# A change to a kernel

A Trainium2 kernel in raw Bass. Each change is traced through the code before it is run; then its result is given, and at the end why.

## The inputs

From the reference program:

~~~python
kernel_name = 'mk_decoder_preln_d2_seqx_r4_01ad80'
~~~

The reference program's inputs, by name, type and shape:

~~~text
x: float32 [2, 1024, 256]
ctx_768: float32 [2, 77, 192]
mask_BxS2_bf1: bool [2, 77]
L0_attn_w_qkv: float32 [768, 256]
L0_attn_w_proj: float32 [256, 256]
L0_xattn_Wq: float32 [256, 256]
L0_xattn_Wk: float32 [192, 256]
L0_xattn_Wv: float32 [192, 256]
L0_xattn_Wo: float32 [256, 256]
L0_ffn_Wg: float32 [256, 8]
L0_ffn_bg: float32 [8]
L0_ffn_We: float32 [8, 256, 256]
L0_ffn_be: float32 [8, 256]
L1_attn_Wi: float32 [256, 256]
L1_attn_bi: float32 [256]
L1_attn_Wh: float32 [256, 256]
L1_attn_bh: float32 [256]
L1_xattn_wq: float32 [256, 256]
L1_xattn_bq: float32 [256]
L1_xattn_wk: float32 [192, 256]
L1_xattn_bk: float32 [256]
L1_xattn_wv: float32 [192, 256]
L1_xattn_bv: float32 [256]
L1_xattn_wo: float32 [256, 256]
L1_xattn_bo: float32 [256]
L1_ffn_router_w: float32 [16, 256]
L1_ffn_correction_bias: float32 [16]
L1_ffn_gate_w: float32 [16, 256, 64]
L1_ffn_up_w: float32 [16, 256, 64]
L1_ffn_down_w: float32 [16, 64, 256]
L1_ffn_shared_gate_w: float32 [512, 256]
L1_ffn_shared_up_w: float32 [512, 256]
L1_ffn_shared_down_w: float32 [256, 512]
~~~

## The kernel

This version passes the check below. Parts that the changes do not touch are left out, as marked.

~~~python
from contextlib import ExitStack
import numpy as np
import concourse.bass as bass
from concourse import mybir
F32 = mybir.dt.float32
BF16 = mybir.dt.bfloat16
F16 = mybir.dt.float16
F32R = mybir.dt.float32r
U8 = mybir.dt.uint8
ALU = mybir.AluOpType
ACT = mybir.ActivationFunctionType
AX = mybir.AxisListType
P = 128
B, S, D = 2, 1024, 256
KD = D // P
NT = B * S // P
TC = 4
NC = NT // TC
CH = TC * P
H, DH = 16, 16
# ... lines 21 to 36 left out
class Prog:
    def __init__(self, nc, ctx):
        self.nc, self.ctx, self.stage = nc, ctx, ""
        self.sems = []
    def sb(self, name, shape, dt=F32, ctx=None):
        return (ctx or self.ctx).enter_context(self.nc.sbuf_tensor(self.stage + name, shape, dt))
    def sem(self, name):
        self.sems.append(self.nc.alloc_semaphore(name=name))
        return self.sems[-1]
# ... lines 46 to 53 left out
def constants(g, x):
# ... lines 55 to 63 left out
    g.x_in = [g.sem(f"x_in{c}") for c in range(NC)]
    zeroed, filled = g.sem("zeroed"), g.sem("filled")
    with nc.Block() as block:
        @block.sync
        def _(sp):
            xv = x.rearrange("(t p) d -> p t d", p=P)
            for c in range(NC):
# ... lines 71 to 97 left out
class ExpertWeights0:
    def __init__(self, g, ctx, a):
# ... lines 100 to 105 left out
        self.a, self.came, self.count = a, g.sem("experts0_came"), 16 * (3 + KD)
        self.split = g.sem("experts0_split")
# ... lines 108 to 123 left out
class RecurrenceWeights:
    def __init__(self, g, ctx, a):
# ... lines 126 to 128 left out
        self.nc, self.a, self.came, self.count = g.nc, a, g.sem("recurrence_came"), 16 * 4
# ... lines 130 to 135 left out
class ExpertWeights1:
# ... lines 137 to 141 left out
    def stage_in(self, g, ctx, a):
        self.whole = [g.sb(f"whole{i}", [P, KD, HID], ctx=ctx) for i in range(2)]
        self.a, self.came, self.split = a, g.sem("experts1_came"), g.sem("experts1_split")
# ... lines 145 to 156 left out
class NextStats:
    def __init__(self, g, n, updated, tile_of):
        self.g, self.updated, self.tile_of = g, updated, tile_of
        self.stats, self.meanvar, self.var_eps, self.rstd = (
            g.sem(f"s{n}_{x}") for x in ("stats", "meanvar", "var_eps", "rstd"))
# ... lines 162 to 169 left out
    def vector(self, v, i):
# ... lines 171 to 174 left out
        if i == NT - 1:
# ... lines 176 to 178 left out
            self.add_eps(v, NC - 1)
# ... lines 180 to 183 left out
        t = self.tile_of(TC * j)
        v.tensor_scalar(self.g.ve[:, t:t + TC], self.g.mv[:, t:t + TC, 1], EPS, None, ALU.add).then_inc(self.var_eps, 1)
    def gpsimd(self, pool):
        for j in range(NC):
            pool.wait_ge(self.var_eps, j + 1)
            t = self.tile_of(TC * j)
            pool.tensor_tensor(self.g.rs[:, t:t + TC], self.g.ve[:, t:t + TC], self.g.neg_half[:, 0:TC],
                               ALU.pow).then_inc(self.rstd, 1)
class Norm:
    def __init__(self, g, n, with_stats=False):
        self.g, self.with_stats = g, with_stats
        if with_stats:
            self.stats, self.meanvar, self.var_eps, self.rstd = (
                g.sem(f"n{n}_{x}") for x in ("stats", "meanvar", "var_eps", "rstd"))
        self.xn, self.turned, self.xnT = g.sem(f"n{n}_xn"), g.sem(f"n{n}_turned"), g.sem(f"n{n}_xnT")
    def normalise(self, v, t):
        g = self.g
        v.tensor_scalar(g.xn[:, t, :], g.x[:, t, :], g.mv[:, t, 0:1], g.rs[:, t:t + 1],
                        ALU.subtract, ALU.mult).then_inc(self.xn, 1)
    def vector(self, v, chunk_ready=None):
        g = self.g
        if not self.with_stats:
            for t in range(NT):
                self.normalise(v, t)
            return
        for c in range(NC + 1):
            if c < NC:
                chunk_ready(c)
                for t in range(TC * c, TC * c + TC):
                    v.bn_stats(g.bn[:, t, :], g.x[:, t, :]).then_inc(self.stats, 1)
                for t in range(TC * c, TC * c + TC):
                    v.wait_ge(self.stats, t + 1)
                    v.bn_aggr(g.mv[:, t, :], g.bn[:, t, :]).then_inc(self.meanvar, 1)
                v.wait_ge(self.meanvar, TC * (c + 1))
                v.tensor_scalar(g.ve[:, TC * c:TC * c + TC], g.mv[:, TC * c:TC * c + TC, 1], EPS, None,
                                ALU.add).then_inc(self.var_eps, 1)
            if c:
                v.wait_ge(self.rstd, c)
                for t in range(TC * (c - 1), TC * c):
                    self.normalise(v, t)
    def gpsimd(self, pool):
        g = self.g
        for c in range(NC if self.with_stats else 0):
            pool.wait_ge(self.var_eps, c + 1)
            pool.tensor_tensor(g.rs[:, TC * c:TC * c + TC], g.ve[:, TC * c:TC * c + TC],
                               g.neg_half[:, 0:TC], ALU.pow).then_inc(self.rstd, 1)
    def tensor(self, pe, c):
        g = self.g
        for t in range(TC * c, TC * c + TC):
            pe.wait_ge(self.xn, t + 1)
            if t >= 2:
                pe.wait_ge(self.xnT, t - 1)
            bank = (g.b4, g.b5)[t % 2]
            for k in range(KD):
                last = pe.transpose(bank[:, k * P:(k + 1) * P], g.xn[:, t, k * P:(k + 1) * P], g.ident[:])
            last.then_inc(self.turned, 1)
    def scalar(self, act, c):
        g = self.g
        for t in range(TC * c, TC * c + TC):
            act.wait_ge(self.turned, t + 1)
            bank = (g.b4, g.b5)[t % 2]
            act.activation(g.xnT[:, :, t * P:(t + 1) * P], bank[:, 0:KD * P].rearrange("p (k n) -> p k n", k=KD),
                           ACT.Copy).then_inc(self.xnT, 1)
def norm_buffers(g, ctx, over=None):
    g.xn = g.sb("xn", [P, NT, D], ctx=ctx) if over is None else over.rearrange("p (t d) -> p t d", d=D)
    g.xnT = g.sb("xnT", [P, KD, B * S], ctx=ctx)
def project(g, n, w, causal, st):
    g.stage = f"p{n}_"
    nc = g.nc
    with ExitStack() as ctx:
        after_rnn = n == 4
        norm_buffers(g, ctx, over=g.hist[:].rearrange("p k b t -> p (k b t)") if after_rnn else None)
        NM = 4 if causal else 2
        if causal:
            wqkv = g.sb("wqkv", [P, KD, 3 * D], ctx=ctx)
        else:
            wq = g.sb("wq", [P, KD, D], ctx=ctx)
            wk = g.sb("wk", [CK, 2, D], ctx=ctx)
            wv = g.sb("wv", [CK, 2, D], ctx=ctx)
            cT = g.sb("cT", [CK, 2, B * M2], ctx=ctx)
            bq = g.sb("bq", [P, KD], ctx=ctx)
            bk = g.sb("bk", [P, KD], ctx=ctx)
            bv = g.sb("bv", [P, D], ctx=ctx)
        parts = g.sb("parts", [P, 3, 3, CH], BF16, ctx=ctx)
        rest = g.sb("rest", [P, 3, CH], ctx=ctx)
        ln = Norm(g, n, with_stats=causal or after_rnn)
        w_in, made, part1, left, part2, part3, vmade, vcopied, ones = (g.sem(f"p{n}_{s}") for s in (
            "w_in", "made", "part1", "left", "part2", "part3", "vmade", "vcopied", "ones"))
        stored = [g.sem(f"p{n}_stored{r}") for r in range(3)]
        banks = [g.b0[:], g.b1[:], g.b2[:], g.b3[:]]
        jobs = [("x", c, m) for c in range(NC) for m in range(NM)]
        if not causal:
            jobs = [("c", 0, m) for m in range(KD)] + jobs
        if causal:
            loads = [(NM * 1, st.load_q, 0), (NM * 2, st.load_q, 1), (NM * 2, st.load_k, 0)]
        else:
            loads = [(KD + 1, st.load_k, 0), (KD + 1, st.load_k, 1)]
            loads += [(KD + NM * (c + 1), st.load_q, c) for c in range(2)]
        bias = not causal and w["bq"] is not None
        back, xup = g.sem(f"p{n}_back"), g.sem(f"p{n}_xup")
        def width(job):
            return CH if job[0] == "x" else B * M2
        with nc.Block() as block:
            @block.sync
            def _(sp):
                if causal:
                    sp.dma_start(wqkv[:], w["wqkv"].rearrange("(k p) n -> p k n", p=P)).then_inc(w_in, 16)
                else:
                    sp.dma_start(cT[:], w["ctxT"].rearrange("(k p) n -> p k n", p=CK)).then_inc(w_in, 16)
                    sp.dma_start(wk[:], w["wk"].rearrange("(k p) n -> p k n", p=CK)).then_inc(w_in, 16)
                    sp.dma_start(wv[:], w["wv"].rearrange("(k p) n -> p k n", p=CK)).then_inc(w_in, 16)
                    sp.dma_start(wq[:], w["wq"].rearrange("(k p) n -> p k n", p=P)).then_inc(w_in, 16)
                    if bias:
                        with nc.allow_non_contiguous_dma("256 biases"):
                            sp.dma_start(bq[:], w["bq"].rearrange("(k p) -> p k", p=P)).then_inc(w_in, 16)
                            sp.dma_start(bk[:], w["bk"].rearrange("(k p) -> p k", p=P)).then_inc(w_in, 16)
                        sp.dma_start(bv[:], w["bv"].partition_broadcast(P)).then_inc(w_in, 16)
                st.load_rows(g, sp)
                for i, job in enumerate(jobs):
                    sp.wait_ge(part3, i + 1)
                    N = width(job)
                    if job[0] == "x":
                        row, scr = (job[2] % KD) * P, (g.q_scr if job[2] < KD else g.k_scr)
                        dst = scr[:, row:row + P, CH * job[1]:CH * job[1] + N]
                    else:
                        dst = g.kc_scr[:, job[2] * P:(job[2] + 1) * P, :]
                    sp.dma_start(dst.rearrange("a p n -> p a n"), parts[:, i % 3, :, 0:N]).then_inc(stored[i % 3], 16)
                    for at, load, x in loads:
                        if at == i:
                            for r in range(3):
                                sp.wait_ge(stored[r], 16 * ((i - 1 - r) // 3 + 1))
                            load(g, sp, x)
                for r in range(3):
                    sp.wait_ge(stored[r], 16 * ((len(jobs) - r + 2) // 3))
            n_w = 1 if causal else (7 if bias else 4)
            @block.tensor
            def _(pe):
                pe.wait_ge(w_in, 16 * n_w)
                if after_rnn:
                    for t in range(NT):
                        if t >= 2:
                            pe.wait_ge(xup, t - 1)
                        for k in range(KD):
                            last = pe.transpose((g.b6, g.b7)[t % 2][:, k * P:(k + 1) * P],
                                                g.hist[:, k, t // (NT // B), P * (t % (NT // B)):P * (t % (NT // B)) + P],
                                                g.ident[:])
                        last.then_inc(back, 1)
                    pe.wait_ge(xup, NT)
                for i, job in enumerate(jobs):
                    if job[0] == "x" and job[2] == 0:
                        ln.tensor(pe, job[1])
                        pe.wait_ge(ln.xnT, TC * (job[1] + 1))
                    if i >= 4:
                        pe.wait_ge(left, i - 3)
                    out = banks[i % 4][:, 0:width(job)]
                    if job[0] == "x":
                        c, m = job[1], job[2]
                        wt = wqkv if causal else wq
                        acc(pe, out, [(wt[:, k, m * P:(m + 1) * P], g.xnT[:, k, CH * c:CH * c + CH])
                                      for k in range(KD)]).then_inc(made, 1)
                    else:
                        m = job[2]
                        acc(pe, out, [(wk[:, k, m * P:(m + 1) * P], cT[:, k, :]) for k in range(2)]).then_inc(made, 1)
                    if causal and job[2] == NM - 1:
                        for t in range(TC * job[1], TC * job[1] + TC):
                            if t >= 2:
                                pe.wait_ge(vcopied, t - 1)
                            acc(pe, (g.b6, g.b7)[t % 2][:, 0:D],
                                [(g.xnT[:, k, t * P:(t + 1) * P], wqkv[:, k, 2 * D:3 * D])
                                 for k in range(KD)]).then_inc(vmade, 1)
                    if not causal and i < B:
                        acc(pe, (g.b6, g.b7)[i][0:M2, 0:D], [(cT[:, k, M2 * i:M2 * i + M2], wv[:, k, :])
                                                            for k in range(2)]).then_inc(vmade, 1)
            @block.scalar
            def _(act):
                nv = 0
                for i, job in enumerate(jobs):
                    if job[0] == "x" and job[2] == 0:
                        ln.scalar(act, job[1])
                    N = width(job)
                    act.wait_ge(made, i + 1)
                    if i >= 3:
                        act.wait_ge(stored[i % 3], 16 * (i // 3))
                    out, src = parts[:, i % 3, 0, 0:N], banks[i % 4][:, 0:N]
                    if bias:
                        if i == 0:
                            act.wait_ge(w_in, 16 * n_w)
                        col = job[2]
                        act.activation(out, src, ACT.Identity,
                                       bias=(bq if job[0] == "x" else bk)[:, col:col + 1]).then_inc(part1, 1)
                    else:
                        act.activation(out, src, ACT.Copy).then_inc(part1, 1)
                    if causal and job[2] == NM - 1:
                        for t in range(TC * job[1], TC * job[1] + TC):
                            act.wait_ge(vmade, t + 1)
                            if t == 0:
                                act.wait_ge(ones, 1)
                            act.activation(g.va[:, t, :, 0:DH],
                                           (g.b6, g.b7)[t % 2][:, 0:D].rearrange("p (h d) -> p h d", d=DH),
                                           ACT.Copy).then_inc(vcopied, 1)
                    if not causal and i < B:
                        act.wait_ge(vmade, i + 1)
                        act.wait_ge(ones, 1)
                        act.activation(g.vc[0:M2, i, :, 0:DH],
                                       (g.b6, g.b7)[i][0:M2, 0:D].rearrange("p (h d) -> p h d", d=DH),
                                       ACT.Copy).then_inc(vcopied, 1)
            @block.vector
            def _(v):
                def chunk_ready(c):
                    if causal:
                        v.wait_ge(g.x_in[c], 16)
                    if after_rnn:
                        for t in range(TC * c, TC * c + TC):
                            v.wait_ge(xup, t + 1)
                def jobs_of(c):
                    for i, job in enumerate(jobs):
                        if (job[1] if job[0] == "x" else -1) != c:
                            continue
                        N = width(job)
                        v.wait_ge(part1, i + 1)
                        if i >= 3:
                            v.wait_ge(part3, i - 2)
                        src, p1, r = banks[i % 4][:, 0:N], parts[:, i % 3, 0, 0:N], rest[:, i % 3, 0:N]
                        if bias:
                            b = (bq if job[0] == "x" else bk)[:, job[2]:job[2] + 1]
                            v.scalar_tensor_tensor(out=r, in0=src, scalar=b, in1=p1, op0=ALU.add,
                                                   op1=ALU.subtract).then_inc(left, 1)
                        else:
                            v.tensor_tensor(r, src, p1, ALU.subtract).then_inc(left, 1)
                        v.wait_ge(left, i + 1)
                        v.tensor_copy(parts[:, i % 3, 1, 0:N], r).then_inc(part2, 1)
                if after_rnn:
                    for t in range(NT):
                        v.wait_ge(back, t + 1)
                        v.tensor_tensor(g.x[:, t, :], (g.b6, g.b7)[t % 2][:, 0:D], g.x[:, t, :],
                                        ALU.add).then_inc(xup, 1)
                if bias:
                    v.wait_ge(w_in, 16 * n_w)
                if not ln.with_stats:
                    ln.vector(v)
                jobs_of(-1)
                if bias:
                    for b in range(B):
                        v.wait_ge(vcopied, B)
                        vb = g.vc[0:M2, b, :, 0:DH]
                        v.tensor_tensor(vb, vb, bv[0:M2, :].rearrange("p (h d) -> p h d", d=DH), ALU.add)
                if ln.with_stats:
                    ln.vector(v, chunk_ready)
                for c in range(NC):
                    jobs_of(c)
                    if c == 1 and st.mask is not None:
                        st.mask_keys(v)
            @block.gpsimd
            def _(pool):
                order = [("n", None), ("s", None)] + [("j", i) for i in range(len(jobs))]
                if not causal:
                    order = [("s", None), ("j", 0), ("j", 1), ("n", None)] + [("j", i) for i in range(2, len(jobs))]
                for what, i in order:
                    if what == "n":
                        ln.gpsimd(pool)
                        continue
                    if what == "s":
                        st.set_rows(pool)
                        pool.memset(g.va[:, :, :, DH:QD] if causal else g.vc[:, :, :, DH:QD], 1.0).then_inc(ones, 1)
                        continue
                    N = width(jobs[i])
                    r, p2, p3 = rest[:, i % 3, 0:N], parts[:, i % 3, 1, 0:N], parts[:, i % 3, 2, 0:N]
                    pool.wait_ge(part2, i + 1)
                    pool.tensor_tensor(p3, r, p2, ALU.subtract).then_inc(part3, 1)
class Stacks:
    def __init__(self, g, n, causal, mask, ctx):
        self.causal, self.mask = causal, mask
        self.first_rows = self.r_max = R_EXTRA
        self.rows = self.r_max + 3
        self.ks = g.sb("ks", [P, B, H, S if causal else M2], BF16, ctx=ctx)
        self.ring = 2 if causal else NC
        self.qs = g.sb("qs", [P, self.ring, H, CH], BF16, ctx=ctx)
        self.ones = g.sb("ones", [P, CH], BF16, ctx=ctx)
        self.k_in = [g.sem(f"k{n}_in{b}") for b in range(B)]
        self.q_in = [g.sem(f"q{n}_in{r}") for r in range(self.ring)]
        self.ones_set, self.rows_in = g.sem(f"k{n}_ones_set"), g.sem(f"k{n}_rows_in")
        self.n_rows = 16 * B * (S // CH if causal else 1)
        if mask is not None:
            self.row8 = g.sb("row8", [P, B * M2], U8, ctx=ctx)
            self.row = g.sb("row", [P, B * M2], ctx=ctx)
            self.row_neg = g.sb("row_neg", [1, B, HG, M2], BF16, ctx=ctx)
            self.col8 = g.sb("col8", [M2, B], U8, ctx=ctx)
            self.col_neg = g.sb("col_neg", [M2, B], ctx=ctx)
            self.mask_in, self.mask_set, self.k_masked = (
                g.sem(f"k{n}_{x}") for x in ("mask_in", "mask_set", "k_masked"))
    def load_rows(self, g, sp):
        if self.mask is not None:
            sp.dma_start(self.row8[:], self.mask.partition_broadcast(P)).then_inc(self.mask_in, 16)
            with g.nc.allow_non_contiguous_dma("77 flags"):
                sp.dma_start(self.col8[:], self.mask.rearrange("(b m) -> m b", b=B)).then_inc(self.mask_in, 16)
        N = CH if self.causal else M2
        sp.wait_ge(self.ones_set, 1)
        src = self.ones[self.r_max:self.rows, 0:N].unsqueeze(1).broadcast_to([3, H, N])
        for b in range(B):
            for half in range(S // CH if self.causal else 1):
                sp.dma_start(self.ks[self.r_max:self.rows, b, :, N * half:N * half + N], src
                             ).then_inc(self.rows_in, 16)
    def set_rows(self, pool):
        pool.memset(self.ones[:], 1.0).then_inc(self.ones_set, 1)
        if self.mask is not None:
            pool.wait_ge(self.mask_in, 32)
            pool.tensor_copy(self.row[:], self.row8[:]).then_inc(self.mask_set, 1)
            pool.tensor_copy(self.col_neg[:], self.col8[:]).then_inc(self.mask_set, 1)
            pool.wait_ge(self.mask_set, 2)
            pool.tensor_scalar(self.row_neg[:], self.row[0:1, :].rearrange("p (b t) -> p b t", b=B).unsqueeze(2)
                               .broadcast_to([1, B, HG, M2]), 1.0, BIG, ALU.subtract, ALU.mult
                               ).then_inc(self.mask_set, 1)
            pool.tensor_scalar(self.col_neg[:], self.col_neg[:], 1.0, BIG * SCALE, ALU.subtract, ALU.mult
                               ).then_inc(self.mask_set, 1)
    def mask_keys(self, v):
        v.wait_ge(self.mask_set, 1)
        for b in range(B):
            v.wait_ge(self.k_in[b], 16 * len(COMBOS))
            kk = self.ks[0:R_EXTRA, b]
            v.tensor_tensor(kk, kk, self.row[0:R_EXTRA, M2 * b:M2 * b + M2].unsqueeze(1)
                            .broadcast_to([R_EXTRA, H, M2]), ALU.mult).then_inc(self.k_masked, 1)
    def load_q(self, g, sp, c, slot=None):
        slot = c if slot is None else slot
        for r, (qp, _) in enumerate(COMBOS):
            sp.dma_start(self.qs[DH * r:DH * r + DH, slot, :, :],
                         g.q_scr[qp, :, CH * c:CH * c + CH].rearrange("(h d) t -> d h t", d=DH)
                         ).then_inc(self.q_in[slot], 16)
    def load_k(self, g, sp, b):
        scr, N = (g.k_scr, S) if self.causal else (g.kc_scr, M2)
        for r, (_, kp) in enumerate(COMBOS):
            sp.dma_start(self.ks[DH * r:DH * r + DH, b, :, :],
                         scr[kp, :, N * b:N * b + N].rearrange("(h d) t -> d h t", d=DH)).then_inc(self.k_in[b], 16)
BEGIN, END = 12, 20
AHEAD = 0.5
def attention_order(causal, first, first_of, steps, steps_of):
    order, later = [], []
    ahead = len(first_of[1]) * AHEAD if causal else 0
    lead = 1 if causal else 2
    if not causal:
        order += [("first", i) for i in first_of[0]] + [("max", 0), ("turn", 0)]
    for p in range(-1, NC):
        a = first_of[p + lead] if p + lead < NC else []
        b = steps_of[p] if p >= 0 else []
        slots = 5 * max(1, len(b))
        begin, end = (BEGIN if p >= 1 else 0, slots - END) if causal and b else (0, max(1, slots - 10))
        todo = [i for i in a if ("first", i) not in order]
        total = sum(first[i][4] + 64 for i in todo)
        done = 0
        for j in range(slots):
            while todo and j >= begin and done < total * (j + 1 - begin) / (end - begin):
# ... lines 534 to 558 left out
    u = NG * NC - 1
# ... lines 560 to 563 left out
def attention(g, n, causal, st, w=None, following=None):
# ... lines 565 to 567 left out
    chunks = [0, 1, 3, 2] if causal else list(range(NC))
# ... lines 569 to 583 left out
    first_of = [[i for i, it in enumerate(first) if it[0] == p] for p in range(NC)]
    steps_of = [[i for i, step in enumerate(steps) if step[0] // NG == p] for p in range(NC)]
# ... lines 586 to 591 left out
    with ExitStack() as ctx:
# ... lines 593 to 606 left out
        s = {k: g.sem(f"a{n}_{k}") for k in names}
        stats = NextStats(g, n, s["xup"], lambda i: TC * chunks[i // TC] + i % TC)
        m_in = [g.sem(f"a{n}_m_in{r}") for r in range(2)]
# ... lines 610 to 625 left out
        with nc.Block() as block:
            @block.sync
            def _(sp):
# ... lines 629 to 638 left out
                for what, i, *h in order:
# ... lines 640 to 645 left out
                    if what == "scores" and h[0] == HG - 1 and ends_unit(i) and steps[i][0] % NG == NG - 1:
                        p = steps[i][0] // NG
                        if p + st.ring < NC:
# ... lines 649 to 669 left out
            def _(pe):
                def first_pass(i):
                    p, qt, h, half, N = first[i]
# ... lines 673 to 682 left out
                    if causal:
                        diag = CH * half + N == P * (TC * (c % 2) + qt + 1)
                        last = pe.matmul(bank[:, 0:N], qs[0:st.first_rows, slot, h, P * qt:P * qt + P],
                                         ks[0:st.first_rows, c // 2, h, CH * half:CH * half + N],
                                         start=True, stop=not diag)
                        if diag:
                            last = pe.matmul(bank[:, N - P:N], g.identb[:], g.mask_qk[:], start=False, stop=True)
# ... lines 690 to 810 left out
            def _(v):
                for what, i, *_ in order:
                    if what == "first":
                        p, qt, h, half, N = first[i]
                        bank = first_banks[i % n_first]
                        v.wait_ge(s["s1"], i + 1)
                        if causal:
                            v.tensor_reduce(mxp[:, p % 2, qt, h, half:half + 1], bank[:, 0:N], AX.X,
                                            ALU.max).then_inc(s["max"], 1)
                        else:
                            if qt == 0 and h == 0 and p >= 2:
                                v.wait_ge(s["nmT"], p - 1)
                            v.tensor_reduce(nm[:, p % 2, qt, HG * h:HG * h + HG],
                                            bank[:, 0:N].rearrange("p (h t) -> p h t", h=HG),
# ... lines 825 to 875 left out
def linear_experts(g, n, w, following):
    g.stage = f"f{n}_"
    nc = g.nc
    with ExitStack() as ctx:
# ... lines 880 to 883 left out
        x_hi, x_lo = g.sem(f"f{n}_x_hi"), g.sem(f"f{n}_x_lo")
# ... lines 885 to 891 left out
        ln = Norm(g, n)
        gmade, chain, gexp, shifted, wready, wT, wTc, ymade, yused, xup = (g.sem(f"f{n}_{k}") for k in (
# ... lines 894 to 897 left out
        with nc.Block() as block:
# ... lines 899 to 903 left out
            def _(pe):
                def gates(c):
                    pe.wait_ge(ln.xnT, TC * (c + 1))
# ... lines 907 to 912 left out
                ln.tensor(pe, 0)
                gates(0)
                for c in range(NC):
                    pe.wait_ge(x_lo, c + 1)
                    for t in range(TC * c, TC * c + TC):
# ... lines 918 to 935 left out
                        if t % TC == 1 and c + 1 < NC:
                            ln.tensor(pe, c + 1)
                        if t % TC == 2 and c + 1 < NC:
                            gates(c + 1)
            @block.scalar
            def _(act):
                for c in range(NC):
                    ln.scalar(act, c)
                    act.wait_ge(ln.xnT, TC * (c + 1))
# ... lines 945 to 951 left out
            def _(pool):
                for c in range(NC):
# ... lines 954 to 958 left out
            def _(v):
# ... lines 960 to 964 left out
                ln.vector(v)
                for c in range(NC):
# ... lines 967 to 997 left out
def recurrence(g, n, w, following):
    g.stage = f"r{n}_"
    nc = g.nc
    with ExitStack() as ctx:
# ... lines 1002 to 1006 left out
        R = 4
        xi = g.sb("xi", [P, R, CH], ctx=ctx)
# ... lines 1009 to 1011 left out
        ln = Norm(g, n)
        wprep, pre, made, left, part1, part2, part3, copied = (g.sem(f"r{n}_{k}") for k in (
            "wprep", "pre", "made", "left", "part1", "part2", "part3", "copied"))
        h_ready, hi_ready, lo_ready, summed = ([g.sem(f"r{n}_{k}{m}") for m in range(KD)] for k in (
            "h_ready", "hi_ready", "lo_ready", "summed"))
        in_banks = (g.b0, g.b1, g.b2, g.b3)
        jobs = [(c, m) for c in range(NC) for m in range(KD)]
# ... lines 1019 to 1021 left out
        def xi_part(q, job):
            c, m = job
            return xip[:, q, m, c // 2, CH * (c % 2):CH * (c % 2) + CH]
        with nc.Block() as block:
# ... lines 1026 to 1030 left out
            def _(pe):
                ln.tensor(pe, 0)
                for i, (c, m) in enumerate(jobs):
                    if m == 0:
                        if c + 1 < NC:
                            ln.tensor(pe, c + 1)
                        pe.wait_ge(ln.xnT, TC * (c + 1))
                    if i >= R:
                        pe.wait_ge(left, i - R + 1)
                    acc(pe, in_banks[i % R][:], [(wi[:, k, m * P:(m + 1) * P], g.xnT[:, k, CH * c:CH * c + CH])
                                                 for k in range(KD)]).then_inc(made, 1)
                pe.wait_ge(part3, len(jobs))
# ... lines 1043 to 1057 left out
                with pe.Fori(0, S // (2 * U)) as it:
                    for half in range(2):
                        for t in range(U):
                            at = it * (2 * U) + (half * U + t + 1)
                            waited = set()
                            for k, q, m, parts in groups:
# ... lines 1064 to 1066 left out
                                for a in parts:
# ... lines 1068 to 1076 left out
            def _(act):
                act.activation(whp[:, 0], wh[:], ACT.Copy).then_inc(wprep, 1)
                act.wait_ge(wprep, 2)
                ln.scalar(act, 0)
                for i, (c, m) in enumerate(jobs):
                    if m == 0 and c + 1 < NC:
                        ln.scalar(act, c + 1)
                    act.wait_ge(made, i + 1)
                    if i >= R:
                        act.wait_ge(part3, i - R + 1)
                    act.activation(xi[:, i % R, :], in_banks[i % R][:], ACT.Identity,
# ... lines 1088 to 1098 left out
            def _(v):
# ... lines 1100 to 1106 left out
                ln.vector(v)
                for i, job in enumerate(jobs):
                    v.wait_ge(left, i + 1)
                    x = xi[:, i % R, :]
                    v.tensor_copy(xi_part(0, job), x).then_inc(part1, 1)
                    v.wait_ge(part1, i + 1)
                    v.tensor_tensor(x, x, xi_part(0, job), ALU.subtract).then_inc(part2, 1)
                    v.wait_ge(part2, 2 * i + 1)
                    v.tensor_copy(xi_part(1, job), x).then_inc(part2, 1)
# ... lines 1116 to 1123 left out
            def _(pool):
# ... lines 1125 to 1130 left out
                for i, job in enumerate(jobs):
                    pool.wait_ge(part2, 2 * (i + 1))
                    pool.tensor_tensor(xi_part(2, job), xi[:, i % R, :], xi_part(1, job),
# ... lines 1134 to 1142 left out
def gated_experts(g, n, w, out):
    g.stage = f"e{n}_"
    nc = g.nc
    with ExitStack() as ctx:
        hT = g.sb("hT", [P, 2, MH, CH], ctx=ctx)
        norm_buffers(g, ctx, over=hT[:, 1].rearrange("p m n -> p (m n)")[:, 0:NT * D])
        wr, cb = w.wr, w.cb
        wd, wd_in = g.sb("wd", [P, MH, D], ctx=ctx), g.sem(f"e{n}_wd_in")
        xh = g.sb("xh", [P, KD, B * S], F32R, ctx=ctx)
        xl = g.sb("xl", [P, KD, B * S], F32R, ctx=ctx)
        x_hi, x_lo = g.sem(f"e{n}_x_hi"), g.sem(f"e{n}_x_lo")
        sc = g.sb("sc", [P, TC, E1], ctx=ctx)
        sb = g.sb("sb", [P, TC, E1], ctx=ctx)
# ... lines 1156 to 1171 left out
        ln = Norm(g, n)
        (logits, scored, chain, combed, cT, c1, parted, gmade, umade, bmade, sgd, hmul, hready, ymade,
         xup, stored, zero) = (g.sem(f"e{n}_{k}") for k in (
             "logits", "scored", "chain", "combed", "cT", "c1", "parted", "gmade", "umade", "bmade",
             "sgd", "hmul", "hready", "ymade", "xup", "stored", "zero"))
# ... lines 1177 to 1179 left out
        with nc.Block() as block:
            @block.sync
            def _(sp):
                sp.dma_start(wd[:], g.inputs["down"].rearrange("(m p) n -> p m n", p=P)).then_inc(wd_in, 16)
                ov = out.rearrange("(t p) d -> p t d", p=P)
                for c in range(NC):
                    sp.wait_ge(xup, TC * (c + 1))
                    sp.dma_start(ov[:, TC * c:TC * c + TC, :], g.x[:, TC * c:TC * c + TC, :]).then_inc(stored, 16)
                sp.wait_ge(stored, 16 * NC)
            @block.tensor
            def _(pe):
                ln.tensor(pe, 0)
                pe.wait_ge(ln.xnT, TC)
# ... lines 1193 to 1204 left out
                def down(c):
                    pe.wait_ge(wd_in, 16)
                    pe.wait_ge(ln.xnT, NT)
# ... lines 1208 to 1216 left out
                for c in range(NC):
                    for m in range(MH):
# ... lines 1219 to 1231 left out
                        if c == 0 and m + 1 < NC:
                            ln.tensor(pe, m + 1)
# ... lines 1234 to 1242 left out
                        if m == ROUTE_AT and c + 1 < NC:
                            pe.wait_ge(ln.xnT, TC * (c + 2))
# ... lines 1245 to 1247 left out
                down(NC - 1)
            @block.scalar
            def _(act):
                def norm(c):
                    ln.scalar(act, c)
                    act.wait_ge(ln.xnT, TC * (c + 1))
# ... lines 1254 to 1263 left out
                for c in range(NC):
                    for m in range(MH):
# ... lines 1266 to 1270 left out
                        if c == 0 and m + 1 < NC:
# ... lines 1272 to 1275 left out
                        if m == ROUTE_AT and c + 1 < NC:
                            scores(c + 1)
            @block.gpsimd
            def _(pool):
                pool.memset(cps[:].rearrange("p a n -> p (a n)"), 0.0).then_inc(zero, 1)
                for c in range(NC):
# ... lines 1282 to 1285 left out
            def _(v):
                ln.vector(v)
# ... lines 1288 to 1318 left out
                def parts(c):
# ... lines 1320 to 1333 left out
                for c in range(NC):
                    for m in range(MH):
# ... lines 1336 to 1347 left out
                        if m == MS - 1:
                            parts(c)
                        if 0 <= m - ROUTE_AT < 3 and c + 1 < NC:
# ... lines 1351 to 1353 left out
                finish(NC - 1)
def decoder(nc, a, out):
    with ExitStack() as ctx:
        g = Prog(nc, ctx)
        g.inputs = a
        g.b0, g.b1, g.b2, g.b3, g.b4, g.b5, g.b6, g.b7 = (
            ctx.enter_context(nc.psum_tensor(f"b{i}", [P, 512], F32)) for i in range(8))
        g.x = g.sb("x", [P, NT, D])
        g.bn = g.sb("bn", [P, NT, 6])
        g.mv = g.sb("mv", [P, NT, 2])
        g.ve = g.sb("ve", [P, NT])
        g.rs = g.sb("rs", [P, NT])
        g.q_scr = nc.dram_tensor("q_scr", (3, D, B * S), BF16)
        g.k_scr = nc.dram_tensor("k_scr", (3, D, B * S), BF16)
        g.kc_scr = nc.dram_tensor("kc_scr", (3, D, B * M2), BF16)
        g.wo_dram = {0: a["L0_attn_wo"], 1: a["L0_xattn_wo"], 4: a["L1_xattn_wo"]}
        constants(g, a["x"])
        with ExitStack() as inner:
            g.stage = "self_"
            g.va = g.sb("va", [P, NT, H, QD], ctx=inner)
            st = Stacks(g, 0, True, None, inner)
            project(g, 0, {"wqkv": a["L0_attn_wqkvT"]}, True, st)
            attention(g, 0, True, st)
        g.stage = "ctx_"
        g.vc = g.sb("vc", [P, B, H, QD])
        rnn_weights = RecurrenceWeights(g, ctx, a)
        with ExitStack() as inner0:
            expert_weights = ExpertWeights0(g, inner0, a)
            w = {"ctxT": a["ctxT"], "wq": a["L0_xattn_Wq"], "wk": a["L0_xattn_Wk"], "wv": a["L0_xattn_Wv"],
                 "bq": None, "bo": None}
            with ExitStack() as inner:
                g.stage = "ctx0_"
                st = Stacks(g, 1, False, a["mask"], inner)
                project(g, 1, w, False, st)
                attention(g, 1, False, st, w, expert_weights)
            linear_experts(g, 2, expert_weights, rnn_weights)
        g.recycle()
        g.stage = "experts1_"
        expert_weights = ExpertWeights1(g, ctx)
        with ExitStack() as history:
            g.hist = g.sb("hist", [P, KD, B, S], ctx=history)
            recurrence(g, 3, rnn_weights, expert_weights)
            g.recycle()
            w = {"ctxT": a["ctxT"], "wq": a["L1_xattn_wq"], "wk": a["L1_xattn_wk"], "wv": a["L1_xattn_wv"],
                 "bq": a["L1_xattn_bq"], "bk": a["L1_xattn_bk"], "bv": a["L1_xattn_bv"], "bo": a["L1_xattn_bo"]}
            with ExitStack() as inner:
                g.stage = "ctx1_"
                st = Stacks(g, 4, False, None, inner)
                project(g, 4, w, False, st)
                attention(g, 4, False, st, w)
        gated_experts(g, 5, expert_weights, out)
def _layout(i):
    def by_feature(w):
        return w.transpose(1, 0, 2).reshape(w.shape[1], -1)
    return {
        "x": i["x"].reshape(B * S, D),
        "ctxT": i["ctx_768"].reshape(B * M2, C2).T,
        "mask": i["mask_BxS2_bf1"].reshape(B * M2).view(np.uint8),
        "L0_attn_wqkvT": i["L0_attn_w_qkv"].T,
        "L0_attn_wo": i["L0_attn_w_proj"].T,
        "L0_xattn_Wq": i["L0_xattn_Wq"], "L0_xattn_Wk": i["L0_xattn_Wk"], "L0_xattn_Wv": i["L0_xattn_Wv"],
        "L0_xattn_wo": i["L0_xattn_Wo"],
        "L0_ffn_Wg": i["L0_ffn_Wg"], "L0_ffn_bg": i["L0_ffn_bg"], "L0_ffn_We": i["L0_ffn_We"], "L0_ffn_be": i["L0_ffn_be"],
        "L1_attn_WiT": i["L1_attn_Wi"].T, "L1_attn_WhT": i["L1_attn_Wh"].T,
        "L1_attn_bi": i["L1_attn_bi"], "L1_attn_bh": i["L1_attn_bh"],
        "L1_xattn_wq": i["L1_xattn_wq"], "L1_xattn_wk": i["L1_xattn_wk"], "L1_xattn_wv": i["L1_xattn_wv"],
        "L1_xattn_bq": i["L1_xattn_bq"], "L1_xattn_bk": i["L1_xattn_bk"], "L1_xattn_bv": i["L1_xattn_bv"],
        "L1_xattn_wo": i["L1_xattn_wo"], "L1_xattn_bo": i["L1_xattn_bo"],
        "router": i["L1_ffn_router_w"].T, "cbias": i["L1_ffn_correction_bias"],
        "gate": np.concatenate([i["L1_ffn_shared_gate_w"].T, by_feature(i["L1_ffn_gate_w"])], axis=1),
        "up": np.concatenate([i["L1_ffn_shared_up_w"].T, by_feature(i["L1_ffn_up_w"])], axis=1),
        "down": np.concatenate([i["L1_ffn_shared_down_w"].T, i["L1_ffn_down_w"].reshape(E1 * 64, D)], axis=0),
    }
def kernel(**inputs):
    import concourse.bacc as bacc
    from concourse.bass_utils import run_bass_kernel_spmd
    nc = bacc.Bacc("TRN2", target_bir_lowering=False, num_devices=1)
    arrays, aps = {}, {}
    for name, value in _layout({k: np.asarray(v) for k, v in inputs.items()}).items():
        value = np.ascontiguousarray(value)
        arrays[f"in_{name}"] = value
        aps[name] = nc.dram_tensor(f"in_{name}", value.shape, mybir.dt.from_np(value.dtype), kind="ExternalInput").ap()
    out = nc.dram_tensor("out", (B * S, D), F32, kind="ExternalOutput").ap()
    decoder(nc, aps, out)
    r = run_bass_kernel_spmd(nc, [arrays], core_ids=[0])
    return r.results[0]["out"].reshape(B, S, D)
DEBUG_STAGES = 6
~~~

## The check

Each version is built for the chip and then run in the instruction-level simulator with its race detector on. The run must end, and the outputs must be finite and agree with the reference within bounds. A version can fail by a data race, a semaphore race, a deadlock, NaN or inf, wrong values, a read of memory that it has not written, or a refusal by the build. The simulator fills memory that was never written with NaN and refuses most reads of bytes that still belong to an earlier tile. The race detector takes semaphore waits and drains, with what follows from them, as order. Queue order serves between TensorE's matmuls and transposes, except in the row-tile case below; on another engine it does not order a compute instruction's write after an earlier compute instruction's read, whatever the distance. It also counts as data races, when nothing orders them, two engines on one PSUM bank and 32-partition quadrant, reads included; two matmuls from different row tiles of one tiling mode into one bank and quadrant; and two Pool instructions in which different Q7 cores both read or both write the same 16 partitions, the cores being counted from each operand's start partition. A wait on an engine's compute instruction covers its earlier compute instructions. Most reads of SBUF or PSUM bytes last written under another tensor's name are refused, padding included.

## Change 1, to the kernel above

~~~diff
--- before.py
+++ after.py
@@ -264,12 +264,13 @@
             bq = g.sb("bq", [P, KD], ctx=ctx)
             bk = g.sb("bk", [P, KD], ctx=ctx)
             bv = g.sb("bv", [P, D], ctx=ctx)
-        parts = g.sb("parts", [P, 3, 3, CH], BF16, ctx=ctx)
+        R = 4 if causal else 3
+        parts = g.sb("parts", [P, R, 3, CH], BF16, ctx=ctx)
         rest = g.sb("rest", [P, 3, CH], ctx=ctx)
         ln = Norm(g, n, with_stats=causal or after_rnn)
         w_in, made, part1, left, part2, part3, vmade, vcopied, ones = (g.sem(f"p{n}_{s}") for s in (
             "w_in", "made", "part1", "left", "part2", "part3", "vmade", "vcopied", "ones"))
-        stored = [g.sem(f"p{n}_stored{r}") for r in range(3)]
+        stored = [g.sem(f"p{n}_stored{r}") for r in range(R)]
         banks = [g.b0[:], g.b1[:], g.b2[:], g.b3[:]]
         jobs = [("x", c, m) for c in range(NC) for m in range(NM)]
         if not causal:
@@ -307,14 +308,14 @@
                         dst = scr[:, row:row + P, CH * job[1]:CH * job[1] + N]
                     else:
                         dst = g.kc_scr[:, job[2] * P:(job[2] + 1) * P, :]
-                    sp.dma_start(dst.rearrange("a p n -> p a n"), parts[:, i % 3, :, 0:N]).then_inc(stored[i % 3], 16)
+                    sp.dma_start(dst.rearrange("a p n -> p a n"), parts[:, i % R, :, 0:N]).then_inc(stored[i % R], 16)
                     for at, load, x in loads:
                         if at == i:
-                            for r in range(3):
-                                sp.wait_ge(stored[r], 16 * ((i - 1 - r) // 3 + 1))
+                            for r in range(min(R, i)):
+                                sp.wait_ge(stored[r], 16 * ((i - 1 - r) // R + 1))
                             load(g, sp, x)
-                for r in range(3):
-                    sp.wait_ge(stored[r], 16 * ((len(jobs) - r + 2) // 3))
+                for r in range(R):
+                    sp.wait_ge(stored[r], 16 * ((len(jobs) - r + R - 1) // R))
             n_w = 1 if causal else (7 if bias else 4)
             @block.tensor
             def _(pe):
@@ -329,9 +330,11 @@
                                                 g.ident[:])
                         last.then_inc(back, 1)
                     pe.wait_ge(xup, NT)
+                ln.tensor(pe, 0)
                 for i, job in enumerate(jobs):
                     if job[0] == "x" and job[2] == 0:
-                        ln.tensor(pe, job[1])
+                        if job[1] + 1 < NC:
+                            ln.tensor(pe, job[1] + 1)
                         pe.wait_ge(ln.xnT, TC * (job[1] + 1))
                     if i >= 4:
                         pe.wait_ge(left, i - 3)
@@ -356,15 +359,15 @@
                                                             for k in range(2)]).then_inc(vmade, 1)
             @block.scalar
             def _(act):
-                nv = 0
+                ln.scalar(act, 0)
                 for i, job in enumerate(jobs):
-                    if job[0] == "x" and job[2] == 0:
-                        ln.scalar(act, job[1])
+                    if job[0] == "x" and job[2] == 0 and job[1] + 1 < NC:
+                        ln.scalar(act, job[1] + 1)
                     N = width(job)
                     act.wait_ge(made, i + 1)
-                    if i >= 3:
-                        act.wait_ge(stored[i % 3], 16 * (i // 3))
-                    out, src = parts[:, i % 3, 0, 0:N], banks[i % 4][:, 0:N]
+                    if i >= R:
+                        act.wait_ge(stored[i % R], 16 * (i // R))
+                    out, src = parts[:, i % R, 0, 0:N], banks[i % 4][:, 0:N]
                     if bias:
                         if i == 0:
                             act.wait_ge(w_in, 16 * n_w)
@@ -403,7 +406,7 @@
                         v.wait_ge(part1, i + 1)
                         if i >= 3:
                             v.wait_ge(part3, i - 2)
-                        src, p1, r = banks[i % 4][:, 0:N], parts[:, i % 3, 0, 0:N], rest[:, i % 3, 0:N]
+                        src, p1, r = banks[i % 4][:, 0:N], parts[:, i % R, 0, 0:N], rest[:, i % 3, 0:N]
                         if bias:
                             b = (bq if job[0] == "x" else bk)[:, job[2]:job[2] + 1]
                             v.scalar_tensor_tensor(out=r, in0=src, scalar=b, in1=p1, op0=ALU.add,
@@ -411,7 +414,7 @@
                         else:
                             v.tensor_tensor(r, src, p1, ALU.subtract).then_inc(left, 1)
                         v.wait_ge(left, i + 1)
-                        v.tensor_copy(parts[:, i % 3, 1, 0:N], r).then_inc(part2, 1)
+                        v.tensor_copy(parts[:, i % R, 1, 0:N], r).then_inc(part2, 1)
                 if after_rnn:
                     for t in range(NT):
                         v.wait_ge(back, t + 1)
@@ -447,7 +450,7 @@
                         pool.memset(g.va[:, :, :, DH:QD] if causal else g.vc[:, :, :, DH:QD], 1.0).then_inc(ones, 1)
                         continue
                     N = width(jobs[i])
-                    r, p2, p3 = rest[:, i % 3, 0:N], parts[:, i % 3, 1, 0:N], parts[:, i % 3, 2, 0:N]
+                    r, p2, p3 = rest[:, i % 3, 0:N], parts[:, i % R, 1, 0:N], parts[:, i % R, 2, 0:N]
                     pool.wait_ge(part2, i + 1)
                     pool.tensor_tensor(p3, r, p2, ALU.subtract).then_inc(part3, 1)
 class Stacks:
~~~

### Trace

**Step 1. Hunks in order.**
- Hunk 1: `R = 4 if causal else 3`. `parts` becomes `[P, R, 3, CH]` BF16 and `stored` gets R semaphores. `rest` stays at three slots.
- Hunk 2 (sync): the store slot is `i % R`. The waits before the loads loop over `range(min(R, i))` with divisor R, and the final waits use R.
- Hunk 3 (tensor): `ln.tensor(pe, 0)` moves ahead of the whole job loop. At each `("x", c, 0)`, chunk c+1 is transposed before the wait for chunk c. Banks b4/b5; semaphores `xn`, `turned`, `xnT`.
- Hunk 4 (scalar): `ln.scalar(act, 0)` moves ahead of the job loop, and chunk c+1 is copied at each `("x", c, 0)`. The unused `nv` goes. The `stored` waits and `parts` slot use R.
- Hunks 5 to 7 (vector, gpsimd): the `parts` index becomes `i % R`, and `rest` keeps `i % 3`.

**Step 2. Space.** Only the causal call grows: one slot is 3·512·2 = 3072 bytes per partition. The large printed tensors there are x 16384, ks 65536, qs 32768, xn 16384, xnT 16384, wqkv 6144, parts 12288, rest 6144 and ones 1024, or 173056 together. `va` adds 1024·QD, and QD and the constants are in left-out lines. A full total cannot be formed, but the growth is small.

**Step 3. Slot reuse of `parts` with R = 4.** Does ACT overwrite slot 0 while it is still being stored? At job 4 ACT runs `act.wait_ge(stored[i % R], 16 * (i // R))`, which is stored[0] >= 16, the store of job 0. At job 7 it waits stored[3] >= 16, and at job 15 stored[3] >= 48, covering jobs 3, 7 and 11. The vector write of part 1 follows `part1` i+1, and the pool write of part 2 follows `part2` i+1, so both inherit the same wait. In `rest`, job i reuses the slot of job i-3, and `v.wait_ge(part3, i - 2)` covers the pool read of job i-3. These reuses are ordered.

**Step 4. Sync counts.** Causal, i = 4: `min(4, 4)` gives r = 0..3, and (3 - r)//4 + 1 = 1 for each, which covers jobs 0 to 3. i = 8: (7 - r)//4 + 1 = 2, jobs 0 to 7. Can the store of job 4, in flight on stored[0], help to meet the wait for 16? Job 4's store follows `part3` 5, which descends from ACT's own wait stored[0] >= 16, so the earlier increments are already complete. Final: (16 - r + 3)//4 = 4 for every r, with four stores per slot. Non-causal, R = 3: at i = 3 the values are 1, 1, 1; at i = 4 they are 2, 1, 1; at i = 6 they are 2, 2, 2. For ten jobs the final counts are 4, 3, 3. All agree with the stores issued.

**Step 5. Pipelined norm in the causal call (n = 0).** PE: `ln.tensor(pe, 0)`, then at job 0 `ln.tensor(pe, 1)`. ACT: `ln.scalar(act, 0)`, then at job 0 `ln.scalar(act, 1)`, and only then `made` 1. PE's tile t waits xnT >= t-1, and ACT supplies it in that order without needing any `made`. The vector engine runs the whole of `ln.vector(v, chunk_ready)` before `jobs_of(0)`, since `jobs_of(-1)` matches no causal job. So `xn` reaches 16 without help from ACT's jobs. At job 4, PE transposes chunk 2; ACT gets there after job 3 and its `vmade` tiles, all of which PE issued earlier. At the last chunk neither side calls the norm. b4/b5 reuse is covered by `pe.wait_ge(self.xnT, t - 1)` in one direction and `turned` in the other. This call finishes.

**Step 6. Call n = 1.** `with_stats = causal or after_rnn` is false, so the vector engine runs `if not ln.with_stats: ln.vector(v)` before `jobs_of(-1)`. All 16 `xn` increments come first. PE's early `ln.tensor(pe, 0)` therefore gets its tiles, and ACT's early `ln.scalar(act, 0)` gets `turned` 1 to 4. The context jobs 0 and 1 follow. No cycle appears here.

**Step 7. Call n = 4.** Here `causal` is false and `after_rnn` is true, so `with_stats` is true and `bias` is set, as `w["bq"]` is given. Jobs 0 and 1 are `("c", 0, 0)` and `("c", 0, 1)`. The vector order is: the `xup` loop (16 tiles), the `w_in` wait, then `jobs_of(-1)`, then the `bv` additions, then `ln.vector(v, chunk_ready)`. Does any early wait of PE or ACT now need something the vector engine gives only after `jobs_of(-1)`?
- PE finishes the `back` transposes and `pe.wait_ge(xup, NT)`, then enters `ln.tensor(pe, 0)`. Its first line is `pe.wait_ge(self.xn, t + 1)`, that is xn >= 1.
- `xn` is incremented only in `normalise`, which for this call is inside `ln.vector(v, chunk_ready)`.
- The vector engine stands earlier, in `jobs_of(-1)`, at `v.wait_ge(part1, i + 1)`, that is part1 >= 1.
- `part1` comes from ACT's job 0. ACT stands before its loop in `ln.scalar(act, 0)`, at `act.wait_ge(self.turned, t + 1)`, turned >= 1.
- `turned` comes from PE's `last.then_inc(self.turned, 1)`, behind the xn wait.

The ring is PE on xn, vector on part1, ACT on turned. Each semaphore starts at 0 and has only this source.

**Step 8. Can anything break the ring?** Before the change, PE and ACT met the norm only at `job[0] == "x" and job[2] == 0`, i = 2 here, after the context jobs had released `part1` 1 and 2. That spacing is gone. Even if ACT skipped its norm, `act.wait_ge(made, 1)` would also need PE past `ln.tensor(pe, 0)`. Pool, with order s, j0, j1, n, waits on `part2` 1, which also comes from the blocked vector engine. SP waits `part3` 1. Nothing outside supplies `xn`.

**Step 9. Weighing.** Slot arithmetic, store counts, bank reuse and the first two calls come out ordered. The third call stops on every schedule, because each engine's waits are in fixed program order. The space total has an unseen part but grows little. The forecast is a hang in `project(g, 4, ...)`, with xn, part1 and turned all at zero.

Verdict before the run: it deadlocks (chance of passing: 2 in 100).

### Result

The version deadlocked.

~~~text
DeadlockException: Deadlock detected!
simulate(): machine quiescent with 35 timeline(s) still parked — deadlock:
  core 0 I-12101: parked on SemWait { wait: SyncWait { sync_type: semaphore, id: 120, ant_name: Some("p4_part3"), wait_mode: sem_ge_imm, wait_value: Some(1), wait_reg: None }, receive_overhead_ns: 0 }
  core 0 I-12210: parked on SemWait { wait: SyncWait { sync_type: semaphore, id: 112, ant_name: Some("n4_xn"), wait_mode: sem_ge_imm, wait_value: Some(1), wait_reg: None }, receive_overhead_ns: 29 }
  core 0 I-12308: parked on SemWait { wait: SyncWait { sync_type: semaphore, id: 113, ant_name: Some("n4_turned"), wait_mode: sem_ge_imm, wait_value: Some(1), wait_reg: None }, receive_overhead_ns: 8 }
[cut]
~~~

## Trying a fix

Step 7 found this ring. I-12210 is parked on n4_xn >= 1, I-12308 on n4_turned >= 1, and I-12101 on p4_part3 >= 1. Both hoisted chunk 0 calls must follow the context jobs; the first x job supplies that place on both engines in every call.

~~~diff
--- before.py
+++ after.py
@@ -331,7 +331,8 @@
                         last.then_inc(back, 1)
                     pe.wait_ge(xup, NT)
-                ln.tensor(pe, 0)
                 for i, job in enumerate(jobs):
                     if job[0] == "x" and job[2] == 0:
+                        if job[1] == 0:
+                            ln.tensor(pe, 0)
                         if job[1] + 1 < NC:
                             ln.tensor(pe, job[1] + 1)
@@ -360,8 +361,10 @@
             @block.scalar
             def _(act):
-                ln.scalar(act, 0)
                 for i, job in enumerate(jobs):
-                    if job[0] == "x" and job[2] == 0 and job[1] + 1 < NC:
-                        ln.scalar(act, job[1] + 1)
+                    if job[0] == "x" and job[2] == 0:
+                        if job[1] == 0:
+                            ln.scalar(act, 0)
+                        if job[1] + 1 < NC:
+                            ln.scalar(act, job[1] + 1)
                     N = width(job)
                     act.wait_ge(made, i + 1)
~~~

In call n = 4 the context jobs now release part1, part2 and vcopied before any wait on xn or turned, so the vector engine reaches ln.vector and Pool reaches its norm. Call n = 0 keeps its order, since job 0 is the first x job. Call n = 1 still has all its xn increments first. No count or buffer changes. The remaining risk is a race in n = 4 or later that the hang hid; that seems small. Chance of passing: 93 in 100.

The patched version passed the check.

The pass confirms that the program ends with chunk 0's norm at the first x job; the patched version was not run on a chip. The patch cures the ring and keeps the pipelining and the four slots. It gives up the early chunk 0 norm in call n = 1, where step 6 found no cycle, so the try's "must follow the context jobs" holds for n = 4 only. The try lists I-12101's wait on `p4_part3` with the ring, but SP only waits behind the ring; its third member in step 7 is the vector engine's wait on `part1`, which the printed part of the message does not show. No run tested the four slots of `parts` alone.

## Why change 1 failed

The deciding rule comes from the code: each engine runs its own waits in program order, so a wait may be hoisted only over work that its supplier does not need first. Before the change, the condition `job[0] == "x" and job[2] == 0` kept the norm waits of PE and ACT behind the context jobs. A chip would hang too; the Trainium skill's page on debugging hangs names unsatisfiable semaphore waits as a cause.

The trace in hindsight. The forecast of the hang was right, and by the real cause. Step 7 decided it, by reading the vector engine's order for n = 4. Step 8 tested whether anything outside could break the ring, and that holds as well.

The failing run settles that the space left open in step 2 was enough, since the build went through. It also shows that calls 0 and 1 of steps 5 and 6 ended, because the engines are parked on semaphores of the call with n = 4. The patched version then ran that call and the stages after it without a race or a wrong value, with the slot arithmetic of steps 3 and 4 unchanged. Step 2 rested in part on left-out lines; the finding did not.

To carry over. When a prologue wait is hoisted ahead of a job loop in a function shared by several calls, check for each call's flags that the engine which raises the awaited semaphore does not first need a job from the loop that was passed over.
